# Edge-weighted graph network layer pair with layer norm over 6250 nodes

A Trainium2 kernel in raw Bass, and a series of changes to it. Each change is traced through the code, then its result is given.

The kernel holds node features in `xs` and `nodes`, and runs 49 bodies of four edge-block pairs per sweep for the first aggregation. Pool gathers table rows by indirect DMA, the Tensor engine forms edge features, messages and one-hot sums in PSUM, the Scalar engine applies activations, and the Vector engine adds each pair's two windows into `acc`. Plane 0 of `acc` holds summed messages and plane 1 holds edge counts in partition 0. After the sweeps, seven groups of seven node tiles are updated and normalised, their rows are stored as three bf16 pieces in `table1`, and a second gather and aggregation leads to the output. All ordering between engines and DMAs comes from explicit semaphores.

## The inputs

The reference program's inputs, by name, type and shape:

~~~text
x: float32 [6250, 128]
src: int32 [200000]
dst: int32 [200000]
edge_attr_64: float32 [200000, 64]
edge_weight: float32 [200000]
L0_gnn_We1: float32 [64, 128]
L0_gnn_be1: float32 [128]
L0_gnn_We2: float32 [128, 128]
L0_gnn_be2: float32 [128]
L0_gnn_Wt: float32 [1, 128]
L0_gnn_bt: float32 [128]
L0_gnn_Wn1: float32 [256, 128]
L0_gnn_bn1: float32 [128]
L0_gnn_Wn2: float32 [128, 128]
L0_gnn_bn2: float32 [128]
L1_gnn_W1: float32 [128, 128]
L1_gnn_b1: float32 [128]
L1_gnn_W2: float32 [128, 128]
L1_gnn_b2: float32 [128]
~~~

## The kernel

This version passes the check below. Parts that the changes do not touch are left out, as marked.

~~~python
from contextlib import ExitStack
import concourse.bass as bass
from concourse import mybir
F32 = mybir.dt.float32
F32R = mybir.dt.float32r
BF16 = mybir.dt.bfloat16
F16 = mybir.dt.float16
I32 = mybir.dt.int32
ALU = mybir.AluOpType
ACT = mybir.ActivationFunctionType
AX = mybir.AxisListType
P = 128
D = 128
K_EDGE = 64
N_NODES = 6250
N_EDGES = 200000
EPS = 1e-5
NT = -(-N_NODES // P)
GT = 7
NG = NT // GT
N_PAD = NT * P
assert NG * GT == NT
TB = 4
BLK = TB * P
RING = 4
NPAIR = -(-N_EDGES // (2 * BLK * RING)) * RING
NBODY = NPAIR // RING
NB = 2 * NPAIR
NTILE = NB * TB
E_PAD = NTILE * P
W_LOG2 = 6
W = 1 << W_LOG2
ACC = N_PAD + W
NBP = 98
NBJ = NB // NBP
assert NBP * NBJ == NB
MAX_SWEEPS = N_PAD // W + 1
FULL_TILES = N_EDGES // P
TAIL = N_EDGES % P
assert TAIL in (0, 32, 64, 96)
CW = 10
CK = CW * NT
VT = 6
VH = VT // 2
CB = 5
NCB = 26
NWIN = CB * NCB
NH = NWIN // 2
C_NODES = NWIN * CW
assert CB > RING and NCB % 2 == 0 and CK <= 512 and NWIN % 2 == 0 and NH <= P and NCB < NBODY
ROUND = 1.5 * 2.0 ** 23
VISIT = 2048
MAX_VISITS = -(-NTILE // VT)
assert NTILE <= VISIT and VISIT * (MAX_VISITS + 1) < 2 ** 24
NP3 = 3
ZK = NP3 * NP3
def gnn_program(nc, x, ea, ew, src, src_tiles, dst_tiles, dst_blocks, We1, be1, We2, be2, Wt, bt, Wn1, bn1, Wn2, bn2,
                W1, b1, W2, b2, out):
    ctx = ExitStack()
    with ctx:
        def sb(name, shape, dt=F32):
            return ctx.enter_context(nc.sbuf_tensor(name, shape, dt))
        def sem(name):
            return ctx.enter_context(nc.semaphore(name))
        def dram(name, shape, dt=F32):
            return nc.dram_tensor(name, shape, dt, kind="Internal").ap()
        table0 = dram("table0", (N_PAD, D))
        table1 = dram("table1", (N_PAD, NP3 * D), BF16)
        ew_rows = dram("ew_rows", (ZK, E_PAD), BF16)
        base_d = dram("base_d", (NB,), I32)
# ... lines 71 to 73 left out
        win_d = dram("win_d", (NWIN,), I32)
        xs = sb("xs", [P, NT, D])
        nodes = sb("nodes", [P, NT, D])
        acc = sb("acc", [P, 2, ACC])
        stats = sb("stats", [P, NT, 6])
        mean = sb("mean", [P, NT])
        half = sb("half", [P, NT])
        var = sb("var", [P, NT])
        rstd = sb("rstd", [P, NT])
        shift = sb("shift", [P, NT])
        we1 = sb("we1", [P, D])
        we2 = sb("we2", [P, D])
        wn1a = sb("wn1a", [P, D])
        wn1b = sb("wn1b", [P, D])
        wn2 = sb("wn2", [P, D])
        w1 = sb("w1", [P, D])
        w2 = sb("w2", [P, D])
        cols = sb("cols", [P, 4])
        be1_c, be2_c, bt_c, b1_c = (cols[:, i:i + 1] for i in range(4))
        bn1_r = sb("bn1_r", [P, D])
        bn2_r = sb("bn2_r", [P, D])
        b2_r = sb("b2_r", [P, D])
        wt_f = sb("wt_f", [ZK, D])
# ... lines 97 to 100 left out
        EC = E_PAD // P
        CROW = CB * CW
        HOT = VT * (P + CK) // 2
# ... lines 104 to 141 left out
        idx = sb("idx", [P, RING, 2 * TB], I32)
        RROW = RING * 2 * TB * D
        big = sb("big", [P, RROW * NP3 // 2])
        assert RROW * NP3 // 2 == RROW + 2 * TB * D + 2 * BLK
        rows = big[:, 0:RROW].rearrange("p (u q t d) -> p u q t d", u=RING, q=2, t=TB)
        msg_flat = big[:, RROW:RROW + 2 * TB * D]
        msg = msg_flat.rearrange("p (q t d) -> p q t d", q=2, t=TB)
        tw = big[:, RROW + 2 * TB * D:RROW + 2 * TB * D + 2 * BLK].rearrange("p (q c) -> p q c", q=2)
        rows1 = big[:, :].bitcast(BF16).rearrange("p (u q t i d) -> p u q t i d", u=RING, q=2, t=TB, i=NP3)
        counts = [big[0:1, s * GT * D:(s + 1) * GT * D].rearrange("p (t d) -> p t d", t=GT) for s in (0, 1)]
        parts = big[:, 0:2 * GT * D * NP3 // 2].bitcast(BF16).rearrange("p (s t i d) -> p s t i d", s=2, t=GT, i=NP3)
        left = big[:, GT * D * NP3:GT * D * NP3 + GT * D].rearrange("p (t d) -> p t d", t=GT)
        ef = sb("ef", [P, 2, BLK])
        half_at = RROW + 2 * TB * D - GT * D
        stages, stages2 = ([a[:, 0:GT * D].rearrange("p (t d) -> p t d", t=GT) for a in pair] for pair in (
            (big[:, RROW + 2 * TB * D:], big[:, half_at:]),
            (ef[:, :, :].rearrange("p q c -> p (q c)"), big[:, half_at - GT * D:])))
        assert NBJ * BLK + 2 * NB <= half_at - GT * D and GT * D * (NP3 + 1) <= RROW + 2 * TB * D
        dst_b = big[0:NBP, 0:NBJ * BLK].bitcast(I32).rearrange("p (j c) -> p j c", j=NBJ)
        cand_row, span_row = big[0:1, NBJ * BLK:NBJ * BLK + NB], big[0:1, NBJ * BLK + NB:NBJ * BLK + 2 * NB].bitcast(I32)
        acc_flat = acc[:, :, :].rearrange("p s n -> p (s n)")
        tleast_all, tgreat_all = (acc_flat[:, i * NTILE:(i + 1) * NTILE].bitcast(I32) for i in (0, 1))
        meets, firsts = (acc_flat[:, i * NTILE:(i + 1) * NTILE] for i in (2, 3))
        tile_up = ew_f
        assert 4 * NTILE <= 2 * ACC and NTILE == EC
        hot = sb("hot", [P, 2, TB, W], F32R)
        hot1 = sb("hot1", [P, 2, TB, W], BF16)
        BANK = 512
        ps = ctx.enter_context(nc.psum_tensor("ps", [P, 8 * BANK], F32))
# ... lines 171 to 176 left out
        p_c = [ps[:, q * BANK:q * BANK + CK] for q in (0, 1)]
        p_cs = ps[0:CROW, 2 * BANK:2 * BANK + D]
        p_cst = ps[:, 3 * BANK:3 * BANK + CROW]
        p_turn, p_prod = ([ps[:, q * BANK:q * BANK + GT * D].rearrange("p (t d) -> p t d", t=GT) for q in pair]
                          for pair in ((0, 4), (2, 6)))
        ident = sb("ident", [P, P])
        x_loaded = [sem(f"x_loaded{g}") for g in range(NG)]
        params_loaded = sem("params_loaded")
        dst_loaded = sem("dst_loaded")
        ew_loaded = sem("ew_loaded")
        consts_made = sem("consts_made")
        base_made = sem("base_made")
        base_stored = sem("base_stored")
        base_loaded = sem("base_loaded")
        sweeps_made = sem("sweeps_made")
        ew_split = sem("ew_split")
        ew_stored = sem("ew_stored")
        wt_placed = sem("wt_placed")
        pool_chain = sem("pool_chain")
# ... lines 196 to 218 left out
        hid_made = sem("hid_made")
        ef_made = sem("ef_made")
        pre_made = sem("pre_made")
        msg_made = sem("msg_made")
        acc_added = sem("acc_added")
        hot_made = sem("hot_made")
        rel_made = sem("rel_made")
        rel1_made = sem("rel1_made")
        windows_moved = sem("windows_moved")
        x1_stats = sem("x1_stats")
        out_chain = sem("out_chain")
        acc_staged = sem("acc_staged")
        upd_mm = sem("upd_mm")
        x1_made = sem("x1_made")
        normed1 = sem("normed1")
        staged1 = sem("staged1")
        turned1 = sem("turned1")
        acc1_made = sem("acc1_made")
        idx1_loaded = [sem(f"idx1_loaded{u}") for u in range(RING)]
        gathered1 = [[sem(f"gathered1{u}{q}") for q in (0, 1)] for u in range(RING)]
        slot1_free = sem("slot1_free")
        hot1_made = sem("hot1_made")
# ... lines 241 to 264 left out
        N_PARAMS = 16
        block = ctx.enter_context(nc.Block())
        def load_params(engine):
            return (engine.value_load(params[0:1, 0:1], min_val=1, max_val=MAX_SWEEPS),
                    engine.value_load(params[0:1, 1:2], min_val=0, max_val=NBODY - NCB - 1),
                    engine.value_load(params[0:1, 2:3], min_val=NCB + 1, max_val=MAX_SWEEPS * NBODY),
                    engine.value_load(params[0:1, 3:4], min_val=NCB + 1, max_val=NBODY))
        def body_at(start, b):
            return nc.s_assert_within(start + b, 0, NBODY - 1,
                                      skip_runtime_bounds_check_because="b ends at NBODY - start")
        def group(ap, g):
            return ap[:, bass.ds(g * GT, GT)]
        def acc_group(g, which=0):
            v = acc[:, which, 0:N_PAD].rearrange("f (p t) -> f t p", t=NT)
            return v[:, bass.ds(g * GT, GT), :]
        @block.sync
        def _(sp):
            for g in range(NG):
                sp.dma_start(xs[:, g * GT:(g + 1) * GT, :],
                             x[:, g * GT * D:(g + 1) * GT * D].rearrange("p (t d) -> p t d", d=D))\
                  .then_inc(x_loaded[g], 16)
                if g == 0:
                    sp.dma_start(dst_b, dst_blocks).then_inc(dst_loaded, 16)
                    sp.dma_start(ew_f, ew).then_inc(ew_loaded, 16)
                    sp.dma_start(dst_t[:, :], dst_tiles).then_inc(dst_loaded, 16)
            for to, of in ((wn1a, Wn1[0:D, :]), (wn1b, Wn1[D:2 * D, :]), (we2, We2), (wn2, Wn2), (w1, W1), (w2, W2)):
                sp.dma_start(to[:, :], of).then_inc(params_loaded, 16)
            for q in (0, 1):
                sp.dma_start(we1[q * K_EDGE:(q + 1) * K_EDGE, :], We1).then_inc(params_loaded, 16)
            with nc.allow_non_contiguous_dma(reason="four bias columns"):
                for i, b in enumerate((be1, be2, bt, b1)):
                    sp.dma_start(cols[:, i:i + 1], b.rearrange("(p a) -> p a", a=1)).then_inc(params_loaded, 16)
            for to, b in ((bn1_r, bn1), (bn2_r, bn2), (b2_r, b2)):
                sp.dma_start(to[:, :], b.rearrange("(a d) -> a d", a=1).to_broadcast([P, D])).then_inc(params_loaded, 16)
            sp.dma_start(wt_f[:, :], Wt.to_broadcast([ZK, D])).then_inc(params_loaded, 16)
            sp.wait_ge(base_made, 2)
            sp.dma_start(base_d.rearrange("(p j) -> p j", j=NBJ), least[:, :]).then_inc(base_stored, 16)
            sp.dma_start(great_d.rearrange("(p j) -> p j", j=NBJ), great[:, :]).then_inc(base_stored, 16)
            sp.dma_start(tleast_d.rearrange("(p j) -> p j", p=NBP), tleast[:, :, :].rearrange("p j t -> p (j t)"))\
              .then_inc(base_stored, 16)
            sp.dma_start(tgreat_d.rearrange("(p j) -> p j", p=NBP), tgreat[:, :, :].rearrange("p j t -> p (j t)"))\
              .then_inc(base_stored, 16)
            sp.wait_ge(base_stored, 64)
            one_row = base_d.rearrange("(a n) -> a n", a=1)
            great_one = great_d.rearrange("(a n) -> a n", a=1)
# ... lines 310 to 338 left out
                        sp.dma_start(ew_s[:, u, :, :], ew_v[:, bass.ds(pair, 1), :, :].rearrange("k a q c -> k (a q) c"))\
                          .then_inc(in_loaded[u], 16)
            sp.wait_ge(win_made, 2)
            for h in (0, 1):
                sp.dma_start(win_d[h * NH:(h + 1) * NH].rearrange("(p a) -> p a", a=1), win_i[0:NH, h:h + 1])\
                  .then_inc(win_stored, 16)
            sp.wait_ge(win_stored, 32)
            sp.dma_start(win_row[:, :], win_d.rearrange("(a n) -> a n", a=1)).then_inc(win_loaded, 16)
            sp.wait_ge(acc_added, sweeps * NB)
            sp.dma_start(src_i, src_tiles).then_inc(src_loaded, 16)
            t1 = table1.rearrange("(p t) d -> p t d", t=NT)
            for g in range(NG):
                sp.wait_ge(parts_made, g + 1)
                sp.dma_start(t1[:, g * GT:(g + 1) * GT, :], parts[:, g % 2].rearrange("p t i d -> p t (i d)"))\
                  .then_inc(table1_stored[g % 2], 16)
            body = sp.alloc_register("body")
            sp.reg_mov(body, 0)
            with sp.Fori(0, sweeps) as s:
                with sp.Fori(0, bodies) as b:
                    done = sp.snap(body, min_val=0, max_val=MAX_SWEEPS * NBODY)
# ... lines 359 to 365 left out
            with sp.Fori(0, NG) as g:
                sp.wait_ge(out_made, g + 1)
                sp.dma_start(ov[:, bass.ds(g * GT, GT), :], xs[:, bass.ds(g * GT, GT), :]).then_inc(out_stored, 16)
            sp.wait_ge(out_stored, 16 * NG)
        @block.gpsimd
        def _(pool):
            pool.memset(ident[:, :], 0.0).then_inc(consts_made, 1)
            pool.memset(ones[:, :].bitcast(F32), 1.0).then_inc(consts_made, 1)
            pool.iota(iota_s[:, :], pattern=[[1, W]], base=0, channel_multiplier=0,
                      allow_small_or_imprecise_dtypes=True).then_inc(consts_made, 1)
            for to, pattern, base, step in ((iota_b, [[1, P]], 0, 0), (iota_k, [[1, CK]], 0, 0),
                                            (blk_up, [[1, NB]], 1, 0),
                                            (win_low, [[0, 1]], 0, CW), (win_off, [[CK, NWIN]], 0, 0)):
                pool.iota(to[:, :], pattern=pattern, base=base, channel_multiplier=step,
                          allow_small_or_imprecise_dtypes=True).then_inc(consts_made, 1)
            pool.memset(zeros[:, :], 0.0).then_inc(consts_made, 1)
            pool.wait_ge(consts_made, 9)
            pool.affine_select(out=ident[:, :], in_=ident[:, :], compare_op=ALU.not_equal, fill=1.0,
                               base=0, pattern=[[-1, P]], channel_multiplier=1).then_inc(consts_made, 1)
            pool.wait_ge(ew_loaded, 16)
            n = 0
            for whole, pieces in ((ew_f, ew_p), (wt_f[:, :], wt_p[:, :, :])):
                if n:
                    pool.wait_ge(params_loaded, 16 * N_PARAMS)
                for i in range(NP3):
                    last = pool.tensor_copy(pieces[:, i, :], whole)
                    if i < NP3 - 1:
                        last.then_inc(pool_chain, 1)
                        pool.wait_ge(pool_chain, n + 1)
                        pool.tensor_tensor(whole, whole, pieces[:, i, :], ALU.subtract).then_inc(pool_chain, 1)
                        pool.wait_ge(pool_chain, n + 2)
                        n += 2
                last.then_inc(ew_split, 1)
            pool.wait_ge(ew_split, 2)
            pool.iota(tile_up, pattern=[[1, NTILE]], base=1, channel_multiplier=0,
                      allow_small_or_imprecise_dtypes=True).then_inc(tile_up_made, 1)
            pool.wait_ge(sweeps_made, 1)
            sweeps, start, total, bodies = load_params(pool)
            def gathers(table, to, loaded, free, landed, times):
                with pool.Fori(0, times) as b:
                    for u in range(RING):
                        pool.wait_ge(free, b * RING + u + 1)
                        pool.wait_ge(loaded[u], b * 16 + 16)
                        pool.sem_inc(pairs_begun, 1)
                        for q in (0, 1):
                            for t in range(TB):
                                at = q * TB + t
                                pool.indirect_dma_start(
                                    to(u, q, t), None, table,
                                    bass.IndirectOffsetOnAxis(ap=idx[:, u, at:at + 1], axis=0))\
                                    .then_inc(landed[u][q], 16)
            pool.wait_ge(table0_stored, 16 * NG)
            gathers(table0, lambda u, q, t: rows[:, u, q, t, :], idx_loaded, slot_free, gathered, sweeps * NBODY)
            for g in range(NG):
                pool.wait_ge(normed1, g + 1)
                if g >= 2:
                    pool.wait_ge(turned1, g - 1)
                pool.tensor_copy((stages2[0], stages[0])[g % 2], nodes[:, g * GT:(g + 1) * GT, :]).then_inc(staged1, 1)
            for s in (0, 1):
                pool.wait_ge(table1_stored[s], 16 * ((NG + 1 - s) // 2))
            gathers(table1, lambda u, q, t: rows1[:, u, q, t].rearrange("p i d -> p (i d)"), idx1_loaded, slot1_free, gathered1, total)
        @block.scalar
        def _(act):
            def root(which):
                act.wait_ge(var_made, which)
                act.activation(var[:, :], var[:, :], ACT.Sqrt).then_inc(root_made, 1)
# ... lines 432 to 443 left out
            def sigmoid(q, n):
                act.wait_ge(z_done, n)
                act.activation(tw[:, q, :], p_z, ACT.Sigmoid, bias=bt_c).then_inc(tw_made, 1)
            def hidden(q, n):
                act.wait_ge(hid_mm, n)
                act.activation(hid[:, q, :], p_hid[q], ACT.Relu, bias=be1_c).then_inc(hid_made, 1)
            def message(q, n):
                act.wait_ge(pre_made, n)
                m = msg[:, q, :, :].rearrange("p t d -> p (t d)")
                act.activation(m, m, ACT.Relu).then_inc(msg_made, 1)
            def pair_step(b, u, first):
                n = b * (2 * RING) + 2 * u
                if not first:
                    act.wait_ge(ef_made, n)
                sigmoid(0, n + 1)
                hidden(0, n + 1)
                if not first:
                    message(0, n - 1)
                hidden(1, n + 2)
                if not first:
                    message(1, n)
                sigmoid(1, n + 2)
            act.wait_ge(params_loaded, 16 * N_PARAMS)
            for u in range(RING):
                pair_step(0, u, u == 0)
            with act.Fori(1, sweeps * NBODY) as b:
                for u in range(RING):
                    pair_step(b, u, False)
            message(0, sweeps * NB)
            message(1, sweeps * NB)
            act.wait_ge(acc_added, sweeps * NB)
            for g in range(NG):
                if g >= 2:
                    act.wait_ge(upd_mm, g - 1)
                act.activation(counts[g % 2], acc_group(g, 1)[0:1], ACT.Copy).then_inc(acc_staged, 1)
                act.activation(stages[g % 2], acc_group(g), ACT.Copy).then_inc(acc_staged, 1)
            root(2)
            act.wait_ge(stats_made, 2)
            for g in range(NG):
                for u in range(GT):
                    t = g * GT + u
                    i = act.activation(nodes[:, t, :],
                                       xs[:, t, :], ACT.Relu,
                                       bias=shift[:, t:t + 1], scale=rstd[:, t:t + 1])
                i.then_inc(normed1, 1)
                act.wait_ge(normed1, g + 1)
                if g >= 2:
                    act.wait_ge(table1_stored[g % 2], 16 * (g // 2))
                act.activation(parts[:, g % 2, :, 0, :], nodes[:, g * GT:(g + 1) * GT, :], ACT.Copy).then_inc(parts_first, 1)
            def move_windows(k, half, windows):
                for i in windows:
                    act.wait_ge(c_built, k * CB + i + 1)
                    act.activation(c_sums[half].rearrange("p a (i n) -> p i n a", i=CB)[:, i, :, :],
                                   p_c[(half * CB + i) % 2].rearrange("p (n a) -> p n a", a=NT), ACT.Copy).then_inc(c_moved, 1)
            def move_rows(batches):
                act.wait_ge(c_done, batches + 1)
                act.activation(c_rows[:, :], p_cs, ACT.Copy).then_inc(c_staged, 1)
            move_windows(0, 0, range(CB))
            with act.Fori(0, (NCB - 2) // 2) as kk:
# ... lines 503 to 513 left out
            for g in range(NG):
                act.wait_ge(hid2_mm, g + 1)
                if g >= 2:
                    act.wait_ge(out_mm, g - 1)
                act.activation(stages[g % 2], p_turn[g % 2], ACT.Relu, bias=b1_c).then_inc(hid2_made, 1)
        @block.tensor
        def _(pe):
            pe.wait_ge(consts_made, 10)
            pe.wait_ge(params_loaded, 16 * N_PARAMS)
            for g in range(NG + 1):
                if g < NG:
# ... lines 525 to 541 left out
            def weight_product(u, q):
                pe.matmul(p_z, wt9[:, :], ew_s[:, u, q, :], start=True, stop=True).then_inc(z_done, 1)
            def hidden_product(u, q):
                k = slice(q * K_EDGE, (q + 1) * K_EDGE)
                pe.matmul(p_hid[q], we1[k, :], ea_s[k, u, :], start=True, stop=True).then_inc(hid_mm, 1)
            def edge_product(q, n):
                pe.wait_ge(hid_made, n)
                pe.matmul(p_ef[q], we2[:, :], hid[:, q, :], start=True, stop=True).then_inc(ef_mm, 1)
            def message_product(q, n):
                pe.wait_ge(ef_made, n)
                for t in range(TB):
                    i = pe.matmul(p_pre[q][:, t * D:(t + 1) * D], ef[:, q, t * P:(t + 1) * P], wn1b[:, :],
                                  start=True, stop=True)
                i.then_inc(pre_mm, 1)
            def aggregate(n):
                pe.wait_ge(msg_made, n)
                pe.wait_ge(hot_made, n)
                for q in (0, 1):
                    for t in range(TB):
                        pe.matmul(p_agg[:, q, 0, :], msg[:, q, t, :], hot_f[:, q, t, :],
                                  start=(t == 0), stop=(t == TB - 1))
                    for t in range(TB):
                        i = pe.matmul(p_agg[0:1, q, 1, :], ones[:, 0:1], hot[:, q, t, :],
                                      start=(t == 0), stop=(t == TB - 1))
                i.then_inc(agg_mm, 1)
            def pair_step(b, u, first):
                n = b * (2 * RING) + 2 * u
                pe.wait_ge(in_loaded[u], b * 32 + 32)
                weight_product(u, 0)
                hidden_product(u, 0)
                hidden_product(u, 1)
                edge_product(0, n + 1)
                pe.wait_ge(tw_made, n + 1)
                weight_product(u, 1)
                edge_product(1, n + 2)
                if not first:
                    aggregate(n)
                message_product(0, n + 1)
                message_product(1, n + 2)
            pe.wait_ge(wt_placed, 16 * NP3)
            pe.wait_ge(nodes_made, NG)
            for u in range(RING):
                pair_step(0, u, u == 0)
            with pe.Fori(1, sweeps * NBODY) as b:
                for u in range(RING):
                    pair_step(b, u, False)
            aggregate(sweeps * NB)
            for g in range(NG):
                pe.wait_ge(acc_staged, 2 * g + 2)
                if g >= 2:
                    pe.wait_ge(x1_made, g - 1)
                for u in range(GT):
                    pe.matmul(p_prod[g % 2][:, u, :], stages[g % 2][:, u, :], wn2[:, :], start=True, stop=False)
                    i = pe.matmul(p_prod[g % 2][:, u, :], counts[g % 2][:, u, :], bn2_r[0:1, :], start=False, stop=True)
                i.then_inc(upd_mm, 1)
            for g in range(NG):
                pe.wait_ge(staged1, g + 1)
                if g >= 2:
                    pe.wait_ge(acc1_made, g - 1)
                for u in range(GT):
                    i = pe.transpose(p_turn[g % 2][:, u, :], (stages2[0], stages[0])[g % 2][:, u, :], ident[:, :])
                i.then_inc(turned1, 1)
            pe.wait_ge(acc1_made, NG)
# ... lines 605 to 607 left out
            def sum_rows(b, u):
                n = b * (2 * RING) + 2 * u
                pe.wait_ge(hot1_made, n + 2)
                for q in (0, 1):
                    pe.wait_ge(gathered1[u][q], b * (16 * TB) + 16 * TB)
                    for t in range(TB):
                        for p in range(NP3):
                            i = pe.matmul(p_agg[:, q, 0, :], rows1[:, u, q, t, p, :], hot1[:, q, t, :],
                                          start=(t == 0 and p == 0), stop=(t == TB - 1 and p == NP3 - 1))
                i.then_inc(slot1_free, 1)
# ... lines 618 to 636 left out
            def row_sums(batches, half, i):
                if i == 0:
                    pe.wait_ge(c_moved, batches * CB + 2)
                    pe.wait_ge(c_staged, batches)
                for a in range(cuts[i], cuts[i + 1]):
                    m = pe.matmul(p_cs, c_sums[half][:, a, :], nodes[:, a, :], start=(a == 0), stop=(a == NT - 1))
                if i == CB - 2:
                    m.then_inc(c_done, 1)
            def turn_rows(batches):
                pe.wait_ge(c_staged, batches + 1)
                pe.wait_ge(c_added, batches)
                pe.sem_inc(turns_begun, 1)
                pe.transpose(p_cst, c_rows[:, :], ident[0:CROW, 0:CROW]).then_inc(c_turned, 1)
            pe.wait_ge(win_loaded, 16)
            pe.wait_ge(normed1, NG)
            def batch(k, half, first):
                for i in range(CB):
                    if i < RING:
                        sum_rows(k, i)
                    if i == CB - 1 and not first:
                        turn_rows(k)
                    count_window(k, half, i)
                    if i < CB - 1 and not first:
                        row_sums(k, 1 - half, i)
# ... lines 661 to 672 left out
            for g in range(NG + 1):
                if g < NG:
# ... lines 675 to 677 left out
                    pe.matmul(p_turn[g % 2][:, 0:4, :], w1[:, :], h[:, 0:4, :], start=True, stop=True)
                    pe.matmul(p_turn[g % 2][:, 4:GT, :], w1[:, :], h[:, 4:GT, :], start=True, stop=True)\
                      .then_inc(hid2_mm, 1)
                m = g - 1
                if m >= 0:
# ... lines 683 to 685 left out
                    for u in range(GT):
                        i = pe.matmul(p_prod[m % 2][:, u, :], stages[m % 2][:, u, :], w2[:, :], start=True, stop=True)
                    i.then_inc(out_mm, 1)
        @block.vector
        def _(dve):
            step = [0]
            def chain(instruction):
                step[0] += 1
                return instruction.then_inc(dve_chain, 1)
            def settle():
                dve.wait_ge(dve_chain, step[0])
            chain(dve.memset(stats[:, :, :], 0.0))
            chain(dve.memset(acc_flat[:, 4 * NTILE:2 * ACC], 0.0))
            dve.wait_ge(dst_loaded, 32)
            by_tile = dst_b.rearrange("p j (t c) -> p j t c", t=TB)
            chain(dve.tensor_reduce(tleast[:, :, :], by_tile, AX.X, ALU.min))
            chain(dve.tensor_reduce(tgreat[:, :, :], by_tile, AX.X, ALU.max))
            settle()
            chain(dve.tensor_reduce(least[:, :], tleast[:, :, :], AX.X, ALU.min))
            dve.tensor_reduce(great[:, :], tgreat[:, :, :], AX.X, ALU.max).then_inc(base_made, 2)
            def layer_norm_scales(which):
                m_even, s_even, m_odd, s_odd = (stats[:, :, i] for i in (1, 2, 4, 5))
                chain(dve.tensor_tensor(mean[:, :], m_even, m_odd, ALU.add))
                chain(dve.tensor_tensor(half[:, :], m_even, m_odd, ALU.subtract))
                chain(dve.tensor_tensor(var[:, :], s_even, s_odd, ALU.add))
                settle()
                chain(dve.tensor_scalar(mean[:, :], mean[:, :], 0.5, None, ALU.mult))
                chain(dve.tensor_scalar(half[:, :], half[:, :], 0.5, None, ALU.mult))
                settle()
                chain(dve.tensor_tensor(half[:, :], half[:, :], half[:, :], ALU.mult))
                settle()
                chain(dve.scalar_tensor_tensor(out=var[:, :], in0=var[:, :], scalar=1.0 / D, in1=half[:, :],
# ... lines 718 to 723 left out
                dve.scalar_tensor_tensor(out=shift[:, :], in0=mean[:, :], scalar=-1.0, in1=rstd[:, :],
                                         op0=ALU.mult, op1=ALU.mult).then_inc(stats_made, 1)
            for g in range(NG):
                dve.wait_ge(x_loaded[g], 16)
# ... lines 728 to 751 left out
            settle()
            dve.tensor_tensor(params[:, 2:3], params[:, 3:4], params[:, 0:1], ALU.mult).then_inc(sweeps_made, 1)
            dve.wait_ge(params_loaded, 16 * N_PARAMS)
            bn1_g = bn1_r[:, :].rearrange("p (a d) -> p a d", a=1).to_broadcast([P, GT, D])
            for g in range(NG + 1):
                if g < NG:
                    x_g = xs[:, g * GT:(g + 1) * GT, :]
                    dve.wait_ge(normed, g + 1)
                    dve.tensor_tensor(x_g, x_g, stages[g % 2], ALU.add).then_inc(xh_made, 1)
                    dve.wait_ge(turned, g + 1)
                    if g >= 2:
# ... lines 763 to 773 left out
            def first_windows():
                chain(dve.tensor_copy(base_now[:, :], base_all[0:1, :]))
                chain(dve.tensor_tensor(rel[:, :].rearrange("p (n t) -> p n t", t=TB),
                                        dst_t[:, :].rearrange("p (n t) -> p n t", t=TB),
                                        base_all[:, :].rearrange("p (n a) -> p n a", a=1).to_broadcast([P, NB, TB]),
                                        ALU.subtract))
                settle()
                chain(dve.memset(rel[:, FULL_TILES + (TAIL > 0):NTILE], -float(2 * N_PAD)))
                if TAIL:
                    chain(dve.memset(rel[TAIL:P, FULL_TILES:FULL_TILES + 1], -float(2 * N_PAD)))
                settle()
            def next_windows(done, n):
                dve.tensor_scalar(rel[:, :], rel[:, :], float(W), None, ALU.subtract).then_inc(done, 1)
                dve.tensor_scalar(base_now[:, :], base_now[:, :], W, N_PAD, ALU.add, ALU.min).then_inc(done, 1)
                dve.wait_ge(done, n * 2 + 2)
                dve.sem_inc(windows_moved, 1)
            iota_t = p_iota.rearrange("p (a w) -> p a w", a=1).to_broadcast([P, TB, W])
            def one_hot(to, b, u, q):
                at = b * (RING * 2 * TB) + (2 * u + q) * TB
                r = rel[:, bass.ds(at, TB)].rearrange("p (t a) -> p t a", a=1).to_broadcast([P, TB, W])
                return dve.tensor_tensor(to[:, q, :, :], iota_t, r, ALU.is_equal)
            first_windows()
            dve.sem_inc(slot_free, RING)
            w = slice(0, NH)
            low, high, first, last, n = (win_n[w, i:i + 1] for i in range(5))
            dve.wait_ge(tile_ends_loaded, 32)
            dve.wait_ge(tile_up_made, 1)
            for h in (0, 1):
                chain(dve.tensor_scalar(low, win_low[w, :], float(h * NH * CW), None, ALU.add))
                chain(dve.tensor_scalar(high, win_low[w, :], float(h * NH * CW + CW - 1), None, ALU.add))
                settle()
                chain(dve.tensor_scalar(meets[w, :], tleast_all[w, :], high, None, ALU.is_le))
                settle()
                chain(dve.scalar_tensor_tensor(out=meets[w, :], in0=tgreat_all[w, :], scalar=low, in1=meets[w, :],
                                               op0=ALU.is_ge, op1=ALU.mult))
                settle()
                chain(dve.scalar_tensor_tensor(out=firsts[w, :], in0=tile_up[w, :], scalar=-float(NTILE + 1), in1=meets[w, :],
                                               op0=ALU.add, op1=ALU.mult))
                settle()
                chain(dve.tensor_reduce(first, firsts[w, :], AX.X, ALU.min))
# ... lines 814 to 821 left out
                settle()
                chain(dve.tensor_scalar(n, n, 1.0 / VT, 0.5 - 0.5 / VT, ALU.mult, ALU.add))
                settle()
                chain(dve.tensor_scalar(n, n, ROUND, None, ALU.add))
                settle()
                chain(dve.tensor_scalar(n, n, ROUND, None, ALU.subtract))
                settle()
                chain(dve.tensor_scalar(n, n, 1.0, float(VISIT), ALU.max, ALU.mult))
                settle()
                dve.tensor_tensor(win_i[w, h:h + 1], n, first, ALU.add).then_inc(win_made, 1)
            chain(dve.memset(acc_flat[:, 0:4 * NTILE], 0.0))
            chain(dve.memset(p_agg, 0.0))
            def window_base(blk):
                return dve.value_load(base_now[0:1, bass.ds(blk, 1)], min_val=0, max_val=N_PAD)
            def add_sums(total, blk, pairs):
                starts = [window_base(blk + q) for q in (0, 1)]
                dve.wait_ge(agg_mm, pairs)
                for q, at in enumerate(starts):
                    to = acc[:, :, bass.ds(at, W)]
                    dve.wait_ge(acc_added, total + q)
                    dve.tensor_tensor(to, p_agg[:, q, :, :], to, ALU.add).then_inc(acc_added, 1)
            def pair_step(s, b, u, first):
                total = s * NB + b * (2 * RING) + 2 * u
                for q in (0, 1):
                    dve.wait_ge(ef_mm, total + q + 1)
                    dve.wait_ge(tw_made, total + q + 1)
                    dve.scalar_tensor_tensor(out=ef[:, q, :], in0=p_ef[q], scalar=be2_c, in1=tw[:, q, :],
                                             op0=ALU.add, op1=ALU.mult).then_inc(ef_made, 1)
                if not first:
                    add_sums(total - 2, b * (2 * RING) + 2 * u - 2, s * NPAIR + b * RING + u)
                for q in (0, 1):
                    one_hot(hot, b, u, q).then_inc(hot_made, 1)
                for q in (0, 1):
                    dve.wait_ge(pre_mm, total + q + 1)
                    dve.wait_ge(gathered[u][q], (s * NBODY + b) * (16 * TB) + 16 * TB)
                    dve.tensor_tensor(msg[:, q, :, :].rearrange("p t d -> p (t d)"), p_pre[q],
                                      rows[:, u, q, :, :].rearrange("p t d -> p (t d)"), ALU.add)\
                       .then_inc(pre_made, 1)
                dve.wait_ge(pre_made, total + 2)
                dve.sem_inc(slot_free, 1)
            with dve.Fori(0, sweeps) as s:
                for u in range(RING):
                    pair_step(s, 0, u, u == 0)
                with dve.Fori(1, NBODY) as b:
                    for u in range(RING):
                        pair_step(s, b, u, False)
                add_sums(s * NB + NB - 2, NB - 2, s * NPAIR + NPAIR)
                dve.wait_ge(acc_added, s * NB + NB)
                next_windows(rel_made, s)
            for g in range(NG):
                x_g = xs[:, g * GT:(g + 1) * GT, :]
                dve.wait_ge(upd_mm, g + 1)
                dve.tensor_tensor(x_g, x_g, p_prod[g % 2], ALU.add).then_inc(x1_made, 1)
                dve.wait_ge(x1_made, g + 1)
                for t in range(g * GT, (g + 1) * GT):
                    i = dve.bn_stats(stats[:, t, :], xs[:, t, :])
                i.then_inc(x1_stats, 1)
            dve.wait_ge(x1_stats, NG)
            layer_norm_scales(2)
            for g in range(NG):
                dve.wait_ge(parts_first, g + 1)
                if g:
                    dve.wait_ge(parts_made, g)
# ... lines 885 to 891 left out
                dve.wait_ge(turned1, g + 1)
                dve.tensor_copy(acc_group(g), p_turn[g % 2]).then_inc(acc1_made, 1)
            first_windows()
            chain(dve.tensor_copy(p_iota, iota_s[:, :]))
            settle()
            dve.wait_ge(acc1_made, NG)
            def add_sums1(batches, total, blk, pairs):
                starts = [window_base(blk + q) for q in (0, 1)]
                dve.wait_ge(c_added, batches)
                dve.wait_ge(slot1_free, pairs + RING)
                for q, at in enumerate(starts):
                    to = acc[:, 0, bass.ds(at, W)]
                    dve.wait_ge(acc1_added, total + q)
                    dve.tensor_tensor(to, p_agg[:, q, 0, :], to, ALU.add).then_inc(acc1_added, 1)
            def pair_hots(b, u):
                for q in (0, 1):
                    one_hot(hot1, b, u, q).then_inc(hot1_made, 1)
            def pair_sums(n, b, u, batches):
                add_sums1(batches, n * (2 * RING) + 2 * u, b * (2 * RING) + 2 * u, n * RING + u + 1)
# ... lines 911 to 958 left out
            def add_rows(batches):
                dve.wait_ge(c_turned, batches)
                to = acc_c[:, bass.ds(batches - 1, 1), :, :].rearrange("p a i n -> p (a i) n")
                dve.tensor_tensor(to, p_cst.rearrange("p (i n) -> p i n", i=CB), to, ALU.add).then_inc(c_added, 1)
            def batch(k, first):
                at = body_at(start, k)
                for i in range(CB):
                    if i < RING:
                        pair_hots(at, i)
                    window_hots(k, i)
                    if i < RING:
                        pair_sums(k, at, i, 1 if first else k)
                if not first:
                    dve.wait_ge(acc1_added, k * (2 * RING) + 2 * RING)
                    add_rows(k)
# ... lines 974 to 996 left out
            for g in range(NG):
                x_g, y = xs[:, g * GT:(g + 1) * GT, :], stages2[g % 2]
                dve.wait_ge(out_mm, g + 1)
                dve.tensor_tensor(y, p_prod[g % 2], b2_g, ALU.add).then_inc(out_chain, 1)
                dve.wait_ge(out_chain, g + 1)
                dve.scalar_tensor_tensor(out=x_g, in0=y, scalar=0.0, in1=x_g, op0=ALU.max, op1=ALU.add)\
                   .then_inc(out_made, 1)
def kernel(x, src, dst, edge_attr_64, edge_weight, **w):
# ... lines 1005 to 1028 left out
    args = {k: nc.dram_tensor(f"in_{k}", a.shape, mybir.dt.from_np(a.dtype), kind="ExternalInput").ap()
            for k, a in arrays.items()}
    out = nc.dram_tensor("out", (P, NT * D), F32, kind="ExternalOutput").ap()
# ... lines 1032 to 1035 left out
~~~

## The check

Each version is built for the chip and then run in the instruction-level simulator with its race detector on. The run must end, and the outputs must be finite and agree with the reference within bounds. A version can fail by a data race (a PSUM bank conflict among them), a semaphore race, a deadlock, NaN or inf, wrong values, a read of memory that it has not written, or a refusal by the build. The simulator fills memory that was never written with NaN and refuses most reads of bytes that still belong to an earlier tile.

## Change 1, to the kernel above

~~~diff
--- before.py
+++ after.py
@@ -81,6 +81,7 @@
         var = sb("var", [P, NT])
         rstd = sb("rstd", [P, NT])
         shift = sb("shift", [P, NT])
+        count_n = sb("count_n", [P, NT])
         we1 = sb("we1", [P, D])
         we2 = sb("we2", [P, D])
         wn1a = sb("wn1a", [P, D])
@@ -148,7 +149,6 @@
         msg = msg_flat.rearrange("p (q t d) -> p q t d", q=2, t=TB)
         tw = big[:, RROW + 2 * TB * D:RROW + 2 * TB * D + 2 * BLK].rearrange("p (q c) -> p q c", q=2)
         rows1 = big[:, :].bitcast(BF16).rearrange("p (u q t i d) -> p u q t i d", u=RING, q=2, t=TB, i=NP3)
-        counts = [big[0:1, s * GT * D:(s + 1) * GT * D].rearrange("p (t d) -> p t d", t=GT) for s in (0, 1)]
         parts = big[:, 0:2 * GT * D * NP3 // 2].bitcast(BF16).rearrange("p (s t i d) -> p s t i d", s=2, t=GT, i=NP3)
         left = big[:, GT * D * NP3:GT * D * NP3 + GT * D].rearrange("p (t d) -> p t d", t=GT)
         ef = sb("ef", [P, 2, BLK])
@@ -225,8 +225,10 @@
         rel_made = sem("rel_made")
         rel1_made = sem("rel1_made")
         windows_moved = sem("windows_moved")
+        x1_chain = sem("x1_chain")
         x1_stats = sem("x1_stats")
         out_chain = sem("out_chain")
+        counts_moved = sem("counts_moved")
         acc_staged = sem("acc_staged")
         upd_mm = sem("upd_mm")
         x1_made = sem("x1_made")
@@ -285,7 +287,6 @@
                   .then_inc(x_loaded[g], 16)
                 if g == 0:
                     sp.dma_start(dst_b, dst_blocks).then_inc(dst_loaded, 16)
-                    sp.dma_start(ew_f, ew).then_inc(ew_loaded, 16)
                     sp.dma_start(dst_t[:, :], dst_tiles).then_inc(dst_loaded, 16)
             for to, of in ((wn1a, Wn1[0:D, :]), (wn1b, Wn1[D:2 * D, :]), (we2, We2), (wn2, Wn2), (w1, W1), (w2, W2)):
                 sp.dma_start(to[:, :], of).then_inc(params_loaded, 16)
@@ -297,6 +298,7 @@
             for to, b in ((bn1_r, bn1), (bn2_r, bn2), (b2_r, b2)):
                 sp.dma_start(to[:, :], b.rearrange("(a d) -> a d", a=1).to_broadcast([P, D])).then_inc(params_loaded, 16)
             sp.dma_start(wt_f[:, :], Wt.to_broadcast([ZK, D])).then_inc(params_loaded, 16)
+            sp.dma_start(ew_f, ew).then_inc(ew_loaded, 16)
             sp.wait_ge(base_made, 2)
             sp.dma_start(base_d.rearrange("(p j) -> p j", j=NBJ), least[:, :]).then_inc(base_stored, 16)
             sp.dma_start(great_d.rearrange("(p j) -> p j", j=NBJ), great[:, :]).then_inc(base_stored, 16)
@@ -346,6 +348,7 @@
             sp.dma_start(win_row[:, :], win_d.rearrange("(a n) -> a n", a=1)).then_inc(win_loaded, 16)
             sp.wait_ge(acc_added, sweeps * NB)
             sp.dma_start(src_i, src_tiles).then_inc(src_loaded, 16)
+            sp.dma_start(count_n[:, :], acc[0:1, 1, 0:N_PAD].rearrange("a (p t) -> a p t", t=NT)).then_inc(counts_moved, 16)
             t1 = table1.rearrange("(p t) d -> p t d", t=NT)
             for g in range(NG):
                 sp.wait_ge(parts_made, g + 1)
@@ -383,10 +386,9 @@
             pool.affine_select(out=ident[:, :], in_=ident[:, :], compare_op=ALU.not_equal, fill=1.0,
                                base=0, pattern=[[-1, P]], channel_multiplier=1).then_inc(consts_made, 1)
             pool.wait_ge(ew_loaded, 16)
+            pool.wait_ge(params_loaded, 16 * N_PARAMS)
             n = 0
             for whole, pieces in ((ew_f, ew_p), (wt_f[:, :], wt_p[:, :, :])):
-                if n:
-                    pool.wait_ge(params_loaded, 16 * N_PARAMS)
                 for i in range(NP3):
                     last = pool.tensor_copy(pieces[:, i, :], whole)
                     if i < NP3 - 1:
@@ -475,7 +477,6 @@
             for g in range(NG):
                 if g >= 2:
                     act.wait_ge(upd_mm, g - 1)
-                act.activation(counts[g % 2], acc_group(g, 1)[0:1], ACT.Copy).then_inc(acc_staged, 1)
                 act.activation(stages[g % 2], acc_group(g), ACT.Copy).then_inc(acc_staged, 1)
             root(2)
             act.wait_ge(stats_made, 2)
@@ -587,12 +588,11 @@
                     pair_step(b, u, False)
             aggregate(sweeps * NB)
             for g in range(NG):
-                pe.wait_ge(acc_staged, 2 * g + 2)
+                pe.wait_ge(acc_staged, g + 1)
                 if g >= 2:
                     pe.wait_ge(x1_made, g - 1)
                 for u in range(GT):
-                    pe.matmul(p_prod[g % 2][:, u, :], stages[g % 2][:, u, :], wn2[:, :], start=True, stop=False)
-                    i = pe.matmul(p_prod[g % 2][:, u, :], counts[g % 2][:, u, :], bn2_r[0:1, :], start=False, stop=True)
+                    i = pe.matmul(p_prod[g % 2][:, u, :], stages[g % 2][:, u, :], wn2[:, :], start=True, stop=True)
                 i.then_inc(upd_mm, 1)
             for g in range(NG):
                 pe.wait_ge(staged1, g + 1)
@@ -868,10 +868,20 @@
                 add_sums(s * NB + NB - 2, NB - 2, s * NPAIR + NPAIR)
                 dve.wait_ge(acc_added, s * NB + NB)
                 next_windows(rel_made, s)
+            dve.wait_ge(counts_moved, 16)
+            def add_bias(g):
+                for t in range(g * GT, (g + 1) * GT):
+                    i = dve.scalar_tensor_tensor(out=xs[:, t, :], in0=bn2_r[:, :], scalar=count_n[:, t:t + 1],
+                                                 in1=xs[:, t, :], op0=ALU.mult, op1=ALU.add)
+                i.then_inc(x1_chain, 1)
+            add_bias(0)
             for g in range(NG):
                 x_g = xs[:, g * GT:(g + 1) * GT, :]
                 dve.wait_ge(upd_mm, g + 1)
+                dve.wait_ge(x1_chain, g + 1)
                 dve.tensor_tensor(x_g, x_g, p_prod[g % 2], ALU.add).then_inc(x1_made, 1)
+                if g < NG - 1:
+                    add_bias(g + 1)
                 dve.wait_ge(x1_made, g + 1)
                 for t in range(g * GT, (g + 1) * GT):
                     i = dve.bn_stats(stats[:, t, :], xs[:, t, :])
~~~

The per-node `bn2` term moves from a matmul over `counts` to `add_bias` on the Vector engine, fed by a DMA that fills `count_n` from `acc`, and the `ew_f` load is issued after the parameters. Two things are to be checked: whether `count_n` holds each node's final count when `add_bias` reads it, and whether each group's `xs` updates and `bn_stats` are ordered by `x1_chain` and `x1_made`.

The DMA into `count_n` follows `sp.wait_ge(acc_added, sweeps * NB)`. Each sweep runs `add_sums` for 196 pairs with two increments each, 392 = `NB`, so every addition to plane 1 of `acc` is complete by then. Element (p, t) takes node `p * NT + t`, the numbering that `acc_group` uses. `dve.wait_ge(counts_moved, 16)` needs the full increment of this one DMA, and the Vector engine reaches it only after its last `acc_added`, so there is no circle and `add_bias` reads final counts.

`add_bias` runs once for each of groups 0 to 6, and the last instruction of each call raises `x1_chain` on an in-order queue. `dve.wait_ge(x1_chain, g + 1)` precedes group g's addition of `p_prod`, while `add_bias(g + 1)` touches only the next group. `bn_stats` follows `dve.wait_ge(x1_made, g + 1)`.

`acc_staged` rises once per group, matching `pe.wait_ge(acc_staged, g + 1)`. The single `ew_f` load still supplies the 16 that Pool awaits.

Verdict: it passes the check.

Result: the version passed the check.

## Change 2, on top of change 1

~~~diff
--- before.py
+++ after.py
@@ -80,8 +80,8 @@
         half = sb("half", [P, NT])
         var = sb("var", [P, NT])
         rstd = sb("rstd", [P, NT])
+        count_n = sb("count_n", [P, NT])
         shift = sb("shift", [P, NT])
-        count_n = sb("count_n", [P, NT])
         we1 = sb("we1", [P, D])
         we2 = sb("we2", [P, D])
         wn1a = sb("wn1a", [P, D])
@@ -183,6 +183,7 @@
         x_loaded = [sem(f"x_loaded{g}") for g in range(NG)]
         params_loaded = sem("params_loaded")
         dst_loaded = sem("dst_loaded")
+        dst_tiles_loaded = sem("dst_tiles_loaded")
         ew_loaded = sem("ew_loaded")
         consts_made = sem("consts_made")
         base_made = sem("base_made")
@@ -225,11 +226,12 @@
         rel_made = sem("rel_made")
         rel1_made = sem("rel1_made")
         windows_moved = sem("windows_moved")
-        x1_chain = sem("x1_chain")
         x1_stats = sem("x1_stats")
         out_chain = sem("out_chain")
+        acc_staged = sem("acc_staged")
         counts_moved = sem("counts_moved")
-        acc_staged = sem("acc_staged")
+        x1_chain = sem("x1_chain")
+        acc_zeroed = sem("acc_zeroed")
         upd_mm = sem("upd_mm")
         x1_made = sem("x1_made")
         normed1 = sem("normed1")
@@ -281,13 +283,14 @@
             return v[:, bass.ds(g * GT, GT), :]
         @block.sync
         def _(sp):
+            sp.dma_start(dst_b, dst_blocks).then_inc(dst_loaded, 16)
             for g in range(NG):
                 sp.dma_start(xs[:, g * GT:(g + 1) * GT, :],
                              x[:, g * GT * D:(g + 1) * GT * D].rearrange("p (t d) -> p t d", d=D))\
                   .then_inc(x_loaded[g], 16)
                 if g == 0:
-                    sp.dma_start(dst_b, dst_blocks).then_inc(dst_loaded, 16)
-                    sp.dma_start(dst_t[:, :], dst_tiles).then_inc(dst_loaded, 16)
+                    sp.dma_start(ew_f, ew).then_inc(ew_loaded, 16)
+                    sp.dma_start(dst_t[:, :], dst_tiles).then_inc(dst_tiles_loaded, 16)
             for to, of in ((wn1a, Wn1[0:D, :]), (wn1b, Wn1[D:2 * D, :]), (we2, We2), (wn2, Wn2), (w1, W1), (w2, W2)):
                 sp.dma_start(to[:, :], of).then_inc(params_loaded, 16)
             for q in (0, 1):
@@ -298,7 +301,6 @@
             for to, b in ((bn1_r, bn1), (bn2_r, bn2), (b2_r, b2)):
                 sp.dma_start(to[:, :], b.rearrange("(a d) -> a d", a=1).to_broadcast([P, D])).then_inc(params_loaded, 16)
             sp.dma_start(wt_f[:, :], Wt.to_broadcast([ZK, D])).then_inc(params_loaded, 16)
-            sp.dma_start(ew_f, ew).then_inc(ew_loaded, 16)
             sp.wait_ge(base_made, 2)
             sp.dma_start(base_d.rearrange("(p j) -> p j", j=NBJ), least[:, :]).then_inc(base_stored, 16)
             sp.dma_start(great_d.rearrange("(p j) -> p j", j=NBJ), great[:, :]).then_inc(base_stored, 16)
@@ -347,8 +349,8 @@
             sp.wait_ge(win_stored, 32)
             sp.dma_start(win_row[:, :], win_d.rearrange("(a n) -> a n", a=1)).then_inc(win_loaded, 16)
             sp.wait_ge(acc_added, sweeps * NB)
+            sp.dma_start(count_n[:, :], acc[0:1, 1, 0:N_PAD].rearrange("a (p t) -> a p t", t=NT)).then_inc(counts_moved, 16)
             sp.dma_start(src_i, src_tiles).then_inc(src_loaded, 16)
-            sp.dma_start(count_n[:, :], acc[0:1, 1, 0:N_PAD].rearrange("a (p t) -> a p t", t=NT)).then_inc(counts_moved, 16)
             t1 = table1.rearrange("(p t) d -> p t d", t=NT)
             for g in range(NG):
                 sp.wait_ge(parts_made, g + 1)
@@ -386,9 +388,10 @@
             pool.affine_select(out=ident[:, :], in_=ident[:, :], compare_op=ALU.not_equal, fill=1.0,
                                base=0, pattern=[[-1, P]], channel_multiplier=1).then_inc(consts_made, 1)
             pool.wait_ge(ew_loaded, 16)
-            pool.wait_ge(params_loaded, 16 * N_PARAMS)
             n = 0
             for whole, pieces in ((ew_f, ew_p), (wt_f[:, :], wt_p[:, :, :])):
+                if n:
+                    pool.wait_ge(params_loaded, 16 * N_PARAMS)
                 for i in range(NP3):
                     last = pool.tensor_copy(pieces[:, i, :], whole)
                     if i < NP3 - 1:
@@ -401,6 +404,7 @@
             pool.wait_ge(ew_split, 2)
             pool.iota(tile_up, pattern=[[1, NTILE]], base=1, channel_multiplier=0,
                       allow_small_or_imprecise_dtypes=True).then_inc(tile_up_made, 1)
+            pool.memset(acc_flat[:, 4 * NTILE:2 * ACC], 0.0).then_inc(acc_zeroed, 1)
             pool.wait_ge(sweeps_made, 1)
             sweeps, start, total, bodies = load_params(pool)
             def gathers(table, to, loaded, free, landed, times):
@@ -695,8 +699,7 @@
             def settle():
                 dve.wait_ge(dve_chain, step[0])
             chain(dve.memset(stats[:, :, :], 0.0))
-            chain(dve.memset(acc_flat[:, 4 * NTILE:2 * ACC], 0.0))
-            dve.wait_ge(dst_loaded, 32)
+            dve.wait_ge(dst_loaded, 16)
             by_tile = dst_b.rearrange("p j (t c) -> p j t c", t=TB)
             chain(dve.tensor_reduce(tleast[:, :, :], by_tile, AX.X, ALU.min))
             chain(dve.tensor_reduce(tgreat[:, :, :], by_tile, AX.X, ALU.max))
~~~

The change gives the `dst_t` load its own semaphore `dst_tiles_loaded`, reorders the input and `count_n` loads, and moves the `memset` of the tail of `acc_flat` to `pool` with `acc_zeroed`. Two things are to be checked: whether `dst_t` has landed when `first_windows` reads it, and whether the tail of `acc_flat` is zeroed before `add_sums` first touches it.

`first_windows` reads `dst_t`, and the diff adds no wait on `dst_tiles_loaded`. SP issues that load under `if g == 0:`, ahead of the `xs` loads of groups 1 to 6. The Vector engine passes `dve.wait_ge(x_loaded[g], 16)` for all seven groups before `first_windows()`. Those loads span 128 partitions and so use all 16 DMA engines. The Trainium skill's page "DMA: Bandwidth & Descriptors" states that an engine's semaphore write lands only after every earlier write from that engine. So `dst_t` has landed.

Pool's `memset` covers columns 6272 to 12671 of `acc_flat`. Plane 1 begins at column 6336, so every `add_sums` reads and writes those bytes through `acc[:, :, bass.ds(at, W)]`. `tile_up_made` is raised by the `iota` ahead of the `memset`, and `acc_zeroed`, new here, gets no wait. The `gathered` waits follow DMAs issued after the `memset`, but the Trainium skill's "GPSIMD Engine Reference" says completion does not hold back the next Pool instruction. The first `add_sums` races with the zeroing of `acc`.

Verdict: it fails with a data race.

Result: the version failed with a data race.

~~~text
RaceCondition: Single-core race (core 0)
READ(acc) without proper synchronization with prior op WRITE(acc) which is Pool instruction #27, but this READ is only synchronized with Pool instructions through #26.
Prior Instruction I-391 :  PL Memset out=[dt.float32@acc_set+6272:[[12672, 128], [1, 6400]]] mode=Const constant=0  update:S[acc_zeroed]++1
Current Instruction I-3802 : DVE TensorTensor out=[dt.float32@acc_set:R[DVE_tmp_3805][[12672, 128], [6336, 2], [1, 64]]] in=[dt.float32@ps_set+3584:[[4096, 128], [1, 128]], dt.float32@acc_set:R[DVE_tmp_3805][[12672, 128], [6336, 2], [1, 64]]] op=AluOpType.add  update:S[acc_added]++1
~~~

## Change 3, on top of change 1

~~~diff
--- before.py
+++ after.py
@@ -80,8 +80,8 @@
         half = sb("half", [P, NT])
         var = sb("var", [P, NT])
         rstd = sb("rstd", [P, NT])
+        count_n = sb("count_n", [P, NT])
         shift = sb("shift", [P, NT])
-        count_n = sb("count_n", [P, NT])
         we1 = sb("we1", [P, D])
         we2 = sb("we2", [P, D])
         wn1a = sb("wn1a", [P, D])
@@ -183,6 +183,7 @@
         x_loaded = [sem(f"x_loaded{g}") for g in range(NG)]
         params_loaded = sem("params_loaded")
         dst_loaded = sem("dst_loaded")
+        dst_tiles_loaded = sem("dst_tiles_loaded")
         ew_loaded = sem("ew_loaded")
         consts_made = sem("consts_made")
         base_made = sem("base_made")
@@ -225,11 +226,12 @@
         rel_made = sem("rel_made")
         rel1_made = sem("rel1_made")
         windows_moved = sem("windows_moved")
-        x1_chain = sem("x1_chain")
         x1_stats = sem("x1_stats")
         out_chain = sem("out_chain")
+        acc_staged = sem("acc_staged")
         counts_moved = sem("counts_moved")
-        acc_staged = sem("acc_staged")
+        x1_chain = sem("x1_chain")
+        acc_zeroed = sem("acc_zeroed")
         upd_mm = sem("upd_mm")
         x1_made = sem("x1_made")
         normed1 = sem("normed1")
@@ -281,13 +283,14 @@
             return v[:, bass.ds(g * GT, GT), :]
         @block.sync
         def _(sp):
+            sp.dma_start(dst_b, dst_blocks).then_inc(dst_loaded, 16)
             for g in range(NG):
                 sp.dma_start(xs[:, g * GT:(g + 1) * GT, :],
                              x[:, g * GT * D:(g + 1) * GT * D].rearrange("p (t d) -> p t d", d=D))\
                   .then_inc(x_loaded[g], 16)
                 if g == 0:
-                    sp.dma_start(dst_b, dst_blocks).then_inc(dst_loaded, 16)
-                    sp.dma_start(dst_t[:, :], dst_tiles).then_inc(dst_loaded, 16)
+                    sp.dma_start(ew_f, ew).then_inc(ew_loaded, 16)
+                    sp.dma_start(dst_t[:, :], dst_tiles).then_inc(dst_tiles_loaded, 16)
             for to, of in ((wn1a, Wn1[0:D, :]), (wn1b, Wn1[D:2 * D, :]), (we2, We2), (wn2, Wn2), (w1, W1), (w2, W2)):
                 sp.dma_start(to[:, :], of).then_inc(params_loaded, 16)
             for q in (0, 1):
@@ -298,7 +301,6 @@
             for to, b in ((bn1_r, bn1), (bn2_r, bn2), (b2_r, b2)):
                 sp.dma_start(to[:, :], b.rearrange("(a d) -> a d", a=1).to_broadcast([P, D])).then_inc(params_loaded, 16)
             sp.dma_start(wt_f[:, :], Wt.to_broadcast([ZK, D])).then_inc(params_loaded, 16)
-            sp.dma_start(ew_f, ew).then_inc(ew_loaded, 16)
             sp.wait_ge(base_made, 2)
             sp.dma_start(base_d.rearrange("(p j) -> p j", j=NBJ), least[:, :]).then_inc(base_stored, 16)
             sp.dma_start(great_d.rearrange("(p j) -> p j", j=NBJ), great[:, :]).then_inc(base_stored, 16)
@@ -347,8 +349,8 @@
             sp.wait_ge(win_stored, 32)
             sp.dma_start(win_row[:, :], win_d.rearrange("(a n) -> a n", a=1)).then_inc(win_loaded, 16)
             sp.wait_ge(acc_added, sweeps * NB)
+            sp.dma_start(count_n[:, :], acc[0:1, 1, 0:N_PAD].rearrange("a (p t) -> a p t", t=NT)).then_inc(counts_moved, 16)
             sp.dma_start(src_i, src_tiles).then_inc(src_loaded, 16)
-            sp.dma_start(count_n[:, :], acc[0:1, 1, 0:N_PAD].rearrange("a (p t) -> a p t", t=NT)).then_inc(counts_moved, 16)
             t1 = table1.rearrange("(p t) d -> p t d", t=NT)
             for g in range(NG):
                 sp.wait_ge(parts_made, g + 1)
@@ -386,9 +388,10 @@
             pool.affine_select(out=ident[:, :], in_=ident[:, :], compare_op=ALU.not_equal, fill=1.0,
                                base=0, pattern=[[-1, P]], channel_multiplier=1).then_inc(consts_made, 1)
             pool.wait_ge(ew_loaded, 16)
-            pool.wait_ge(params_loaded, 16 * N_PARAMS)
             n = 0
             for whole, pieces in ((ew_f, ew_p), (wt_f[:, :], wt_p[:, :, :])):
+                if n:
+                    pool.wait_ge(params_loaded, 16 * N_PARAMS)
                 for i in range(NP3):
                     last = pool.tensor_copy(pieces[:, i, :], whole)
                     if i < NP3 - 1:
@@ -401,6 +404,7 @@
             pool.wait_ge(ew_split, 2)
             pool.iota(tile_up, pattern=[[1, NTILE]], base=1, channel_multiplier=0,
                       allow_small_or_imprecise_dtypes=True).then_inc(tile_up_made, 1)
+            pool.memset(acc_flat[:, 4 * NTILE:2 * ACC], 0.0).then_inc(acc_zeroed, 1)
             pool.wait_ge(sweeps_made, 1)
             sweeps, start, total, bodies = load_params(pool)
             def gathers(table, to, loaded, free, landed, times):
@@ -695,8 +699,7 @@
             def settle():
                 dve.wait_ge(dve_chain, step[0])
             chain(dve.memset(stats[:, :, :], 0.0))
-            chain(dve.memset(acc_flat[:, 4 * NTILE:2 * ACC], 0.0))
-            dve.wait_ge(dst_loaded, 32)
+            dve.wait_ge(dst_loaded, 16)
             by_tile = dst_b.rearrange("p j (t c) -> p j t c", t=TB)
             chain(dve.tensor_reduce(tleast[:, :, :], by_tile, AX.X, ALU.min))
             chain(dve.tensor_reduce(tgreat[:, :, :], by_tile, AX.X, ALU.max))
@@ -792,6 +795,7 @@
                 at = b * (RING * 2 * TB) + (2 * u + q) * TB
                 r = rel[:, bass.ds(at, TB)].rearrange("p (t a) -> p t a", a=1).to_broadcast([P, TB, W])
                 return dve.tensor_tensor(to[:, q, :, :], iota_t, r, ALU.is_equal)
+            dve.wait_ge(dst_tiles_loaded, 16)
             first_windows()
             dve.sem_inc(slot_free, RING)
             w = slice(0, NH)
@@ -830,6 +834,7 @@
                 settle()
                 dve.tensor_tensor(win_i[w, h:h + 1], n, first, ALU.add).then_inc(win_made, 1)
             chain(dve.memset(acc_flat[:, 0:4 * NTILE], 0.0))
+            dve.wait_ge(acc_zeroed, 1)
             chain(dve.memset(p_agg, 0.0))
             def window_base(blk):
                 return dve.value_load(base_now[0:1, bass.ds(blk, 1)], min_val=0, max_val=N_PAD)
~~~

The change reorders the input and `count_n` loads, splits `dst_tiles_loaded` from `dst_loaded`, and moves the `memset` of the tail of `acc_flat` to `pool`, with Vector-engine waits on `dst_tiles_loaded` and `acc_zeroed`. Two things are to be checked: whether every read of `dst_t` follows the wait on `dst_tiles_loaded`, and whether every use of the tail of `acc_flat` follows the wait on `acc_zeroed`.

SP's `dst_t` load adds 16 to `dst_tiles_loaded`, and `dve.wait_ge(dst_tiles_loaded, 16)` stands before the first `first_windows()`, which reads `dst_t`. The second call comes later on the same in-order queue, so it too follows the wait. `dst_loaded` is now raised by the `dst_b` load alone, so its 16 covers exactly the bytes that the first reductions read.

Pool's `memset` fills columns `4 * NTILE` = 6272 up to `2 * ACC` = 12672 and raises `acc_zeroed` to 1. Its earlier waits are on constants, input loads and its own split, so it needs nothing from the Vector engine. `meets`, `firsts`, `tleast_all` and `tgreat_all` are four slices of 1568 columns ending at 6272, so their use and the Vector `memset` of `0:4 * NTILE` avoid the tail. `dve.wait_ge(acc_zeroed, 1)` precedes the sweeps and therefore every `add_sums`. The Scalar engine's reads and the `count_n` DMA wait for `acc_added` to reach `sweeps * NB`, so they come after those additions.

Verdict: it passes the check.

Result: the version passed the check.
